# A change to a kernel

A Trainium2 kernel in raw Bass. Each change is traced through the code before it is run; then its result is given, and at the end why.

## The inputs

From the reference program:

~~~python
kernel_name = 'mk_gnn_resnorm_d4_gnn_r8_202e2d'
~~~

The reference program's inputs, by name, type and shape:

~~~text
x: float32 [256, 768]
src: int32 [4096]
dst: int32 [4096]
edge_type_3: int32 [4096]
L0_gnn_query_embs: float32 [8, 64, 768]
L0_gnn_W_rel1: float32 [3, 768, 768]
L0_gnn_W_root1: float32 [768, 768]
L0_gnn_b1: float32 [768]
L0_gnn_W_rel2: float32 [3, 768, 768]
L0_gnn_W_root2: float32 [768, 768]
L0_gnn_b2: float32 [768]
L0_gnn_Wg: float32 [768, 1536]
L0_gnn_bg: float32 [768]
L0_gnn_Wq: float32 [768, 1536]
L0_gnn_bq: float32 [768]
L1_gnn_W1: float32 [768, 768]
L1_gnn_b1: float32 [768]
L1_gnn_W2: float32 [768, 768]
L1_gnn_b2: float32 [768]
L2_gnn_W: float32 [768, 768]
L2_gnn_b: float32 [768]
L3_gnn_W1: float32 [3, 768, 768]
L3_gnn_q1: float32 [768, 4]
L3_gnn_k1: float32 [768, 4]
L3_gnn_b1: float32 [768]
L3_gnn_W2: float32 [3, 768, 768]
L3_gnn_q2: float32 [768, 1]
L3_gnn_k2: float32 [768, 1]
L3_gnn_b2: float32 [768]
~~~

## The kernel

This version passes the check below. Parts that the changes do not touch are left out, as marked.

~~~python
from contextlib import ExitStack
import concourse.bass as bass
from concourse import mybir
P = 128
N = 256
NM = N // P
F = 768
FC = F // P
FH = F // 2
E = 4096
EC = E // P
R = 3
B = 8
NB = N // B
L = 64
LH = 32
NJ = 4
JS = NB // NJ
STEPS = B * JS
HEADS = (4, 1)
BANKS = 8
RAW = 3
RING = FC
HOT = 4
ATT = 4
LAG = 3
CHUNKS = (slice(0, 512), slice(512, 2 * F))
REDS = STEPS + LAG
BIG = 1e30
EPS = 1e-5
EPS_Z = 1e-16
SLOPE = 0.2
ALU = mybir.AluOpType
ACT = mybir.ActivationFunctionType
AX = mybir.AxisListType
# ... lines 36 to 40 left out
WEIGHTS = ["WgT_q"]
GATE_AT = []
# ... lines 43 to 49 left out
BY_POOL = [WEIGHTS.index(_n) for _n in ("WgT_q", "W1_1", "W2_0")]
def plan_tiles():
# ... lines 52 to 77 left out
    for k in range(2):
# ... lines 79 to 82 left out
        if k == 0:
            t += [(("att", m, h), "V") for m in range(NM) for h in range(2)]
            t += [(("hT", c), "S") for c in range(FC)]
        else:
            t += [(("out", 3, m, h), "V") for m in range(NM) for h in range(2)]
    return t
TILES = plan_tiles()
NUMBER = {name: i for i, (name, _) in enumerate(TILES)}
KIND = dict(TILES)
DRAINS = {name: sum((e == "A") == (KIND[name] == "A") for _, e in TILES[:i + 1]) for name, i in NUMBER.items()}
HIGHS = {name: sum(e == "S" for _, e in TILES[:i + 1]) for name, i in NUMBER.items()}
def build(nc, a, out):
    ctx = ExitStack()
    with ctx:
        def sem(name):
            return ctx.enter_context(nc.semaphore(name))
        def sb(name, shape, dt=F32, stack=ctx):
            return stack.enter_context(nc.sbuf_tensor(name, shape, dt))
        raw = sb("weight_raw", [P, RAW, F])
        Wr = sb("weight_split", [P, RING, 2, F], F32R)
        HA = sb("colsA", [P, 2, FC, N], F32R)
        HB = sb("colsB", [P, 2, FC, N], F32R)
        QX = sb("qi_cols", [P, 2, FC, N], F32R)
        TY = sb("y_rows", [P, NM, F])
        Hf = sb("h_cols", [P, FC, N])
        Acnt = sb("edge_counts", [P, NM, R, N])
# ... lines 109 to 114 left out
        qk = [sb(f"qk{k}", [P, FC, 2 * HEADS[k]]) for k in range(2)]
        qks = [sb(f"qk_split{k}", [P, FC, 2, 2 * HEADS[k]], F32R) for k in range(2)]
        fold = [sb(f"fold{k}", [4 * HEADS[k], 2 * HEADS[k]]) for k in range(2)]
        wqk = [sb(f"wqk{k}", [P, 2, FC, R * 2 * HEADS[k]], F32R) for k in range(2)]
        QN = sb("q_of_node", [P, NM, R * 2 * HEADS[0]])
        KT = window[0:R * 2 * HEADS[0], :]
# ... lines 121 to 147 left out
        with ExitStack() as stage:
            sb("moving_stays_1", [P, B, 2, F], F32R, stage)
            Y = sb("products", [P, 2, NM, R, F], F32R, stage)
        with ExitStack() as stage:
            U = sb("edge_scores", [P, NM, HEADS[0], R, N], F32, stage)
            PT = sb("edge_weights_T", [P, NM, HEADS[0], R, N], F32, stage)
# ... lines 154 to 159 left out
        def flat(t):
            return t[:, :, :].rearrange("p c n -> p (c n)")
# ... lines 162 to 173 left out
        ps = ctx.enter_context(nc.psum_tensor("ps", [P, BANKS, 512], F32))
        gsum = [ps[:, 3 * i:3 * i + 3, :].rearrange("p b n -> p (b n)") for i in range(2)]
        gqi = [ps[:, 6 + h, 0:FH] for h in range(2)]
        def psum(name, width, parts=P):
            return ps[0:parts, NUMBER[name] % BANKS, 0:width]
        tile_full = sem("tile_full")
        drained = {"A": sem("drained_by_act"), "V": sem("drained_by_dve")}
        raw_in = [sem(f"raw_in{s}") for s in range(RAW)]
        high_made = sem("high_made")
        low_by_pool = sem("low_by_pool")
        low_by_dve = sem("low_by_dve")
        chunks_used = sem("chunks_used")
        tile_high = sem("tile_high")
        ints_in = sem("ints_in")
# ... lines 188 to 207 left out
        prods_summed = sem("prods_summed")
# ... lines 209 to 218 left out
        AFTER = {"h0": 0, "gate0": FC, "h1": 2 * FC, "gcn": 3 * FC}
        th_ready = sem("th_ready")
        gate_scaled = sem("gate_scaled")
        gate_added = sem("gate_added")
# ... lines 223 to 239 left out
        def wait_drained(eng, *names):
            most = {}
            for name in names:
                e = "A" if KIND[name] == "A" else "V"
                most[e] = max(most.get(e, 0), DRAINS[name])
            for e, n in most.items():
                eng.wait_ge(drained[e], n)
        def wait_split(eng, n):
            i = (n - 1) // FC
            same = sum((k in BY_POOL) == (i in BY_POOL) for k in range(i))
            eng.wait_ge(low_by_pool if i in BY_POOL else low_by_dve, same * FC + (n - 1) % FC + 1)
        def wait_full(eng, name):
            eng.wait_ge(tile_full, NUMBER[name] + 1)
        def place_hg(queue, m):
            for q in range(B // NM):
                b = m * (B // NM) + q
                for part in range(2):
                    rows = hg[q * NB:(q + 1) * NB, part, m, :].bitcast(F32)
                    queue.dma_start(Mt[(2 + part) * LH:(3 + part) * LH, b, :, :].bitcast(F32),
                                    rows.unsqueeze(1).broadcast_to([NB, 2, F])).then_inc(hg_in[b], 16)
        @block.sync
        def _(sp):
            for k, name in enumerate(("dst", "src", "etype")):
                sp.dma_start(idx[:, k, :], a[name].rearrange("(p c) -> p c", p=P)).then_inc(ints_in, 16)
            loaded = [0]
            def load_until(i, chunk=0):
                while loaded[0] < min(i * FC + chunk, len(WEIGHTS) * FC):
                    j = loaded[0]
                    if j >= RAW:
                        wait_split(sp, j - RAW + 1)
                    w = a[WEIGHTS[j // FC]].rearrange("(c p) n -> p c n", p=P)
                    sp.dma_start(raw[:, j % RAW, :], w[:, j % FC, :]).then_inc(raw_in[j % RAW], 16)
                    loaded[0] += 1
            qT_rows = a["qT"].rearrange("(c p) n -> p c n", p=P)
            sp.dma_start(q_raw[:, :, :], qT_rows).then_inc(q_in, 16)
            load_until(0, RAW)
            sp.dma_start(x_raw[:, :, :], a["xT"].rearrange("(c p) n -> p c n", p=P)).then_inc(x_in, 16)
            sp.dma_start(bg_raw[:, :], a["bg"]).then_inc(small_in, 16)
            sp.dma_start(bcol[:, :, :], a["bias_cols"]).then_inc(small_in, 16)
            for k in range(2):
                sp.dma_start(qk[k][:, :, :], a[f"qk{k}"]).then_inc(small_in, 16)
            q_rows = a["q"].rearrange("(b h l) f -> b l h f", h=2, l=LH)
            def place_q(g, b, u):
                for n in range(NJ):
                    sp.dma_start(qrep[n * LH:(n + 1) * LH, u, :, :],
                                 q_rows[bass.ds(b, 1), :, :, :].rearrange("o l h f -> (o l) h f")).then_inc(
                        qrep_in[u], 16)
            for g in range(2):
                load_until(GATE_AT[g] - 1, RAW - 1)
                wait_drained(sp, ("agg", g, FC - 1))
                for u in range(2):
                    place_q(g, u, u)
                load_until(GATE_AT[g], RAW - 1)
                for m in range(NM):
                    wait_drained(sp, ("hg", g, m, 1))
                    place_hg(sp, m)
                load_until(GATE_AT[g], 2 * RAW - 1)
                with sp.Fori(1, B // 2) as i2:
                    for u in range(2):
                        sp.wait_ge(prod_ready, i2 * (4 * JS) + (4 + 2 * (STEPS * g + JS * (u - 1))))
                        place_q(g, i2 * 2 + u, u)
            load_until(GATE_AT[1] + 3, RAW - 1)
            sp.wait_ge(gate_added, FC + 1)
            sp.dma_start(xrows[:, :, :], a["x"].rearrange("(m p) f -> p m f", p=P)).then_inc(x_rows_in, 16)
            for k in range(2):
                sp.dma_start(brow[:, k, :], a[f"brow{k}"].partition_broadcast(P)).then_inc(brow_in, 16)
            load_until(WEIGHTS.index("gcn3"))
            sp.wait_ge(xplus_ready, 1)
            sp.dma_start(brow[:, 0, :], a["brow2"].partition_broadcast(P)).then_inc(brow_in, 16)
            load_until(WEIGHTS.index("W1_0"), RAW)
            sp.wait_ge(xplus_ready, 2)
            sp.dma_start(brow[:, 1, :], a["brow3"].partition_broadcast(P)).then_inc(bias1_in, 16)
            load_until(len(WEIGHTS))
            for m in range(NM):
                sp.wait_ge(x_ready, 2 * (NM * 3 + m + 1))
                sp.dma_start(out[m * P:(m + 1) * P, :], xrows[:, m, :]).then_inc(out_done, 16)
            sp.wait_ge(out_done, 16 * NM)
        @block.gpsimd
        def _(pool):
# ... lines 319 to 332 left out
            for k in range(2):
                c = slice(3 * k, 3 * k + 3)
                pool.tensor_tensor(qT[1][:, c, :], q_raw[:, c, :], qT[0][:, c, :], ALU.subtract).then_inc(q_split, 1)
                pool.wait_ge(q_split, k + 1)
            def split_weight(i):
                for c in range(FC):
                    j = i * FC + c
                    pool.wait_ge(high_made, j + 1)
                    pool.tensor_tensor(Wr[:, c, 1, :], raw[:, j % RAW, :], Wr[:, c, 0, :], ALU.subtract).then_inc(
                        low_by_pool, 1)
                    wait_split(pool, j + 1)
            split_weight(BY_POOL[0])
            pool.wait_ge(bg_high, 1)
            pool.tensor_tensor(bg[:, 1, :], bg_raw[:, :], bg[:, 0, :], ALU.subtract).then_inc(bg_split, 1)
            pool.wait_ge(bg_split, 1)
            pool.wait_ge(x_high, 1)
            pool.tensor_tensor(HB[:, 1, :, :], x_raw[:, :, :], HB[:, 0, :, :], ALU.subtract).then_inc(x_split, 1)
            wait_drained(pool, ("qg", 3, 1))
            wait_full(pool, ("AgT", 1))
# ... lines 352 to 359 left out
            for g in range(2):
# ... lines 361 to 370 left out
                pool.wait_ge(tanh_ready, FC * (g + 1))
                pool.tensor_tensor(thT, thT, Hf[:, :, :], ALU.subtract).then_inc(th_ready, 1)
                for c in range(FC):
                    pool.wait_ge(gate_scaled, FC * g + c + 1)
                    pool.tensor_tensor(alpha[:, c, :], alpha[:, c, :], Hf[:, c, :], ALU.add).then_inc(gate_added, 1)
            for k in range(3):
                pool.wait_ge(x_ready, 2 * NM * (k + 1))
                pool.wait_ge(brow_in, 16 * (2 if k < 2 else 3))
                for m in range(NM):
                    ins = pool.tensor_tensor(xplus[:, m, :], xrows[:, m, :], brow[:, k % 2, :], ALU.add)
# ... lines 381 to 385 left out
        def _(pe):
            weight = [0]
            def product(out, x, y, start, stop):
                pe.matmul(out, x[0], y[0], start=start, stop=False, skip_group_check=True)
                pe.matmul(out, x[0], y[1], start=False, stop=False, skip_group_check=True)
                return pe.matmul(out, x[1], y[0], start=False, stop=stop, skip_group_check=True)
            def parts(t, *at):
                return [t[(slice(None), part) + at] for part in range(2)]
            def acquire(name):
                i = NUMBER[name]
                if i >= BANKS:
                    wait_drained(pe, TILES[i - BANKS][0])
            def stream(name, groups, operands, ready=None, first=True, last=True):
                i = weight[0]
                assert WEIGHTS[i] == name, (WEIGHTS[i], name)
                weight[0] += 1
                for n, group in enumerate(groups):
                    for c in range(FC):
                        if n == 0:
                            if ready is not None:
                                ready(c)
                            wait_split(pe, FC * i + c + 1)
                        for tile, out in group:
                            if c == 0 and first:
                                acquire(tile)
                            x, y = operands(tile, c, [Wr[:, c, 0, :], Wr[:, c, 1, :]])
                            mm = product(out, x, y, first and c == 0, last and c == FC - 1)
                            if last and c == FC - 1:
                                mm.then_inc(tile_full, 1)
                        if n == len(groups) - 1 and not (last and c == FC - 1):
                            mm.then_inc(chunks_used, 1)
                if last:
                    pe.drain().then_inc(chunks_used, 1)
            def rows_product(name, tiles, cols, ready=None, first=True, by_rows=False):
                tiles = [(t, psum(t, FH)) for t in tiles]
                groups = [tiles[:2], tiles[2:]] if by_rows else [tiles]
                stream(name, groups,
                       lambda t, c, w: (cols(c, t[-2]), [p[:, t[-1] * FH:(t[-1] + 1) * FH] for p in w]), ready,
                       first)
            def cols_product(name, tiles, x, ready=None, first=True, last=True, by_tile=False):
                tiles = [(t, psum(t, N)) for t in tiles]
                stream(name, [[t] for t in tiles] if by_tile else [tiles],
                       lambda t, c, w: ([p[:, t[-1] * P:(t[-1] + 1) * P] for p in w], parts(x, c)), ready, first, last)
            def of(t):
                return lambda c, m: parts(t, c, slice(m * P, (m + 1) * P))
            def four(*name):
                return [name + (m, h) for m in range(NM) for h in range(2)]
            def six(*name):
                return [name + (c,) for c in range(FC)]
            def after(what):
                return lambda c: pe.wait_ge(cols_out, AFTER[what] + c + 1)
            def qk_rows(k, r):
                C = 2 * HEADS[k]
                i = weight[0]
                assert WEIGHTS[i] == f"W{k + 1}T_{r}"
                weight[0] += 1
                for c in range(FC):
                    wait_split(pe, FC * i + c + 1)
                    for h in range(2):
                        t, f = ("wq", k, r, h), slice(h * FH, (h + 1) * FH)
                        if c == 0:
                            acquire(t)
                        pe.matmul(psum(t, FH, 2 * C), qks[k][:, c, :, :].rearrange("p a c -> p (a c)"),
                                  Wr[:, c, 0, f], start=(c == 0), stop=False, skip_group_check=True)
                        mm = pe.matmul(psum(t, FH, C), qks[k][:, c, 0, :], Wr[:, c, 1, f],
                                       start=False, stop=(c == FC - 1), skip_group_check=True)
                        if c == FC - 1:
                            mm.then_inc(tile_full, 1)
                    if c < FC - 1:
                        mm.then_inc(chunks_used, 1)
                pe.drain().then_inc(chunks_used, 1)
            def qk_transposes(k):
                C = 2 * HEADS[k]
                acquire(("wqk", k))
                wait_drained(pe, ("wq", k, R - 1, 0), ("wq", k, R - 1, 1))
                for r in range(R):
                    for c in range(FC):
                        o = c * R * C + r * C
                        mm = pe.matmul(psum(("wqk", k), 512)[:, o:o + C], wq_rows[r][0:2 * C, c * P:(c + 1) * P],
                                       fold[k][:, :], start=True, stop=True)
                mm.then_inc(tile_full, 1)
            def graph_transposes():
# ... lines 468 to 482 left out
            def edge_chunk(c, u, first, last):
                pe.wait_ge(hot_ready, c + 1)
                for m in range(NM):
                    for h in range(2):
                        mm = pe.matmul(psum(("A", m, h), FH), hot[u][:, F + m * P:F + (m + 1) * P],
                                       hot[u][:, h * FH:(h + 1) * FH], start=first, stop=last,
                                       skip_group_check=True)
                mm.then_inc(hot_used, 1)
                return mm
# ... lines 492 to 512 left out
            for g in range(2):
# ... lines 514 to 530 left out
                def gate_sum(i, k):
                    if k % JS == 0:
                        pe.wait_ge(hg_placed, i * (B // NM) + (B * g + k // JS + 1))
                    for n in range(3):
                        if n < 2:
                            pe.wait_ge(prod_ready, i * STEPS + (2 * (STEPS * g + k) + 1 + n))
                        mm = pe.matmul(gsum[k % 2][:, n * 512:(n + 1) * 512], sel[:, k % JS, :],
                                       Mt_graph[:, bass.ds(i * (B // NM) + k // JS, 1), n * 512:(n + 1) * 512],
                                       start=True, stop=True)
                        if n != 1:
                            mm.then_inc(sum_ready, 1)
                def gate_reduce(k, added):
                    pe.wait_ge(halves_added, added)
                    z = P - NJ - k * NJ
                    for h in range(2):
                        mm = pe.matmul(gqi[h], window[:, z:z + P], att[:, k % ATT, 0, h * FH:(h + 1) * FH],
                                       start=(k == 0), stop=(k == STEPS // NM - 1), skip_group_check=True)
                    mm.then_inc(prods_summed, 1)
                wait_drained(pe, ("wq", g, R - 1, 0), ("wqk", g))
                pe.wait_ge(sel_made, 4)
# ... lines 551 to 568 left out
                cols_product("WqT_h", six("alpha", g), HA, last=False)
                cols_product("WqT_q", six("alpha", g), QX, lambda c: wait_drained(pe, ("qiT", g, c)), first=False,
                             by_tile=(g == 1))
            for h in range(2):
                pe.wait_ge(gate_added, FC + (h + 1) * (FC // 2))
                for m in range(NM):
                    acquire(("out", 0, m, h))
# ... lines 576 to 579 left out
            def to_cols(tiles, rows, ready):
                for m in range(NM):
                    for t in tiles:
                        c = t[-1]
                        if m == 0:
                            acquire(t)
                        if c % (FC // 2) == 0:
                            ready(m, c // (FC // 2))
                        mm = pe.transpose(psum(t, N)[:, m * P:(m + 1) * P], rows[:, m, c * P:(c + 1) * P], ident[:, :])
                        if m == NM - 1:
                            mm.then_inc(tile_full, 1)
            def x_to_cols(k):
                to_cols(six("xT", k), xrows, lambda m, h: pe.wait_ge(x_ready, 2 * (NM * k + m) + h + 1))
            def x_chunk(k):
                return lambda c: wait_drained(pe, ("xT", k, c))
# ... lines 595 to 625 left out
            for k in range(2):
                H, C = HEADS[k], 2 * HEADS[k]
                x = (HB, HA)[k]
                acquire(("KT", k))
                for c in range(FC):
                    wait_drained(pe, ("hT", c) if k else ("xT", 2, c))
                    mm = product(psum(("KT", k), N, R * C), parts(wqk[k], c), parts(x, c), c == 0, c == FC - 1)
                mm.then_inc(tile_full, 1)
# ... lines 634 to 661 left out
                for m in range(NM):
                    for h in range(2):
                        name = ("att", m, h) if k == 0 else ("out", 3, m, h)
                        acquire(name)
                        D = F // H if k == 0 else FH
                        for e in range(FH // D):
                            head = (2 * h + e) if k == 0 else 0
                            f0 = h * FH + e * D
                            for n in range(R * NM):
# ... lines 671 to 675 left out
                if k == 0:
                    to_cols([("hT", c) for c in range(FC)], yrows,
                            lambda m, h: pe.wait_ge(elu_rows, m + 1) if h == 0 else None)
        @block.scalar
        def _(act):
            def drain_copy(name, dst, src):
                wait_full(act, name)
                act.activation(dst, src, ACT.Copy).then_inc(drained["A"], 1)
            split = [0, 0]
            def split_to(i, chunk=0):
                for j in range(split[0], min(i * FC + chunk, len(WEIGHTS) * FC)):
                    act.wait_ge(raw_in[j % RAW], 16 * (j // RAW + 1))
                    if j >= RING:
                        act.wait_ge(chunks_used, j - RING + 1)
                    act.activation(Wr[:, j % RING, 0, :], raw[:, j % RAW, :], ACT.Copy).then_inc(high_made, 1)
                    split[0] = j + 1
            def split_ahead(chunk=FC - 1):
                split[1] += 1
                split_to(split[1], chunk)
            def warm(function):
                act.activation(scratch[:, :], epsc[:, :], function)
            def split_high(name, dst, src):
                wait_full(act, name)
                act.activation(dst, src, ACT.Copy).then_inc(tile_high, 1)
            def four(*name):
                return [name + (m, h) for m in range(NM) for h in range(2)]
            act.wait_ge(q_in, 16)
            for k in range(2):
                c = slice(3 * k, 3 * k + 3)
                act.activation(qT[0][:, c, :], q_raw[:, c, :], ACT.Copy).then_inc(q_high, 1)
            split_to(1)
            act.wait_ge(small_in, 16 * 4)
            act.activation(bg[:, 0, :], bg_raw[:, :], ACT.Copy).then_inc(bg_high, 1)
            act.wait_ge(x_in, 16)
            act.activation(HB[:, 0, :, :], x_raw[:, :, :], ACT.Copy).then_inc(x_high, 1)
            for m in range(NM):
                drain_copy(("A", m, 0), Acnt[:, m, :, :].rearrange("p r n -> p (r n)")[:, 0:FH], psum(("A", m, 0), FH))
# ... lines 713 to 718 left out
            for g in range(2):
                def drain_qk(r):
                    drain_copy(("wq", g, r, 0), wq_rows[r][0:4 * HEADS[g], 0:FH], psum(("wq", g, r, 0), FH, 4 * HEADS[g]))
                for r in range(R):
                    if r < R - 1:
                        split_ahead()
                        drain_qk(r)
                    if g == 0 and r == 0:
# ... lines 727 to 729 left out
                        act.wait_ge(qg_placed, 16 * 8)
                    split_ahead()
                    for t in four("Y", g, r):
                        split_high(t, Y[:, 0, t[-2], r, t[-1] * FH:(t[-1] + 1) * FH], psum(t, FH))
                if g == 0:
                    act.wait_ge(small_in, 16 * 4)
                split_ahead()
                for c in range(FC):
                    wait_full(act, ("agg", g, c))
                    act.activation(Hf[:, c, :], psum(("agg", g, c), N), ACT.Relu,
                                   bias=bcol[:, g, c:c + 1]).then_inc(drained["A"], 1)
                split_ahead()
                for t in four("hg", g):
                    split_high(t, hg[:, 0, t[-2], t[-1] * FH:(t[-1] + 1) * FH], psum(t, FH))
                split_to(GATE_AT[g], RAW - 1)
                drain_qk(R - 1)
                split_high(("wqk", g), wqk[g][:, 0, :, :].rearrange("p c n -> p (c n)"),
                           psum(("wqk", g), FC * R * 2 * HEADS[g]))
                warm(ACT.Sigmoid)
                def sigmoids(first, end):
                    with act.Fori(first // 2, end // 2) as i:
                        for k in range(2):
                            for n in range(2):
                                act.wait_ge(sum_ready, i * 4 + (2 * STEPS * g + 2 * k + n + 1))
                                v = gsum[k][:, CHUNKS[n]]
                                act.activation(v, v, ACT.Sigmoid).then_inc(sig_ready, 1)
                def drain_qi(m):
                    act.wait_ge(prods_summed, REDS * g + LAG + STEPS // NM * (m + 1))
                    for h in range(2):
                        ins = act.activation(yrows[:, m, h * FH:(h + 1) * FH], gqi[h], ACT.Copy)
                    ins.then_inc(qi_rows, 1)
                half = STEPS // NM + LAG + 1
# ... lines 762 to 764 left out
                drain_qi(1)
                for c in range(FC):
                    wait_full(act, ("qiT", g, c))
                    act.activation(thT[:, c, :], psum(("qiT", g, c), N), ACT.Tanh).then_inc(tanh_ready, 1)
                    split_high(("qiT", g, c), QX[:, 0, c, :], psum(("qiT", g, c), N))
                split_ahead(FC)
                split_ahead()
                split_ahead()
                for c in range(FC):
                    wait_full(act, ("alpha", g, c))
                    act.activation(alpha[:, c, :], psum(("alpha", g, c), N), ACT.Sigmoid,
                                   bias=bcol[:, 2, c:c + 1]).then_inc(drained["A"], 1)
            def layer_norm_std(k):
                warm(ACT.Sqrt)
                for m in range(NM):
                    act.wait_ge(var_ready, NM * k + m + 1)
                    act.activation(mv[:, m, 2:3], mv[:, m, 1:2], ACT.Sqrt, bias=epsc[:, :]).then_inc(std_ready, 1)
            def drain_x(k):
                for c in range(FC):
                    split_high(("xT", k, c), HB[:, 0, c, :], psum(("xT", k, c), N))
            def drain_gcn(k, slot):
                split_ahead()
                for t in four("Yg", k):
                    split_high(t, Yg[:, 0, slot, t[-2], t[-1] * FH:(t[-1] + 1) * FH], psum(t, FH))
            act.wait_ge(const_made, 9)
            layer_norm_std(0)
            drain_x(0)
            drain_gcn(0, 0)
            for c in range(FC):
                wait_full(act, ("agg", 2, c))
# ... lines 795 to 798 left out
            drain_x(1)
            drain_gcn(2, 0)
            layer_norm_std(2)
            drain_x(2)
            for k in range(2):
                H, C = HEADS[k], 2 * HEADS[k]
                drain_copy(("KT", k), KT[0:R * C, :], psum(("KT", k), N, R * C))
                drain_copy(("QN", k), QN[:, :, 0:R * C], psum(("QN", k), NM * R * C).rearrange("p (m c) -> p m c", m=NM))
                wait_drained(act, ("QN", k))
                for i in range((H * R + 1) // 2):
                    wait_full(act, ("Kb", k, i))
                    for e in range(2 * i, min(2 * i + 2, H * R)):
                        h, r = e // R, e % R
                        ins = act.activation(U[:, 0, h, r, :], psum(("Kb", k, i), 512)[:, (e % 2) * N:(e % 2 + 1) * N],
# ... lines 813 to 815 left out
                def exps(m):
                    act.wait_ge(nmax_ready, NM * k + m + 1)
                    for h in range(H):
                        v = U[:, m, h, :, :].rearrange("p r n -> p (r n)")
                        act.activation(v, v, ACT.Exp, bias=smx[:, m, 1, h:h + 1]).then_inc(e_ready, 1)
                for r in range(R):
                    split_ahead()
                    if r == 0:
                        for m in range(NM):
# ... lines 825 to 840 left out
        def _(dve):
            links = [0]
            def link(ins):
                links[0] += 1
                ins.then_inc(dve_chain, 1)
                dve.wait_ge(dve_chain, links[0])
            def drain_copy(name, dst, src):
                wait_full(dve, name)
                dve.tensor_copy(dst, src).then_inc(drained["V"], 1)
            split = [0, 0]
            def split_to(i, chunk=0):
                for j in range(split[0], min(i * FC + chunk, len(WEIGHTS) * FC)):
                    if j // FC not in BY_POOL:
                        dve.wait_ge(high_made, j + 1)
                        dve.tensor_tensor(Wr[:, j % RING, 1, :], raw[:, j % RAW, :], Wr[:, j % RING, 0, :],
                                          ALU.subtract).then_inc(low_by_dve, 1)
                    split[0] = j + 1
            def split_ahead(chunk=FC - 1):
                split[1] += 1
                split_to(split[1], chunk)
            def split_low(name, dst, src, high):
                dve.wait_ge(tile_high, HIGHS[name])
                dve.tensor_tensor(dst, src, high, ALU.subtract).then_inc(drained["V"], 1)
            def four(*name):
                return [name + (m, h) for m in range(NM) for h in range(2)]
            def half(t):
                return slice(t[-1] * FH, (t[-1] + 1) * FH)
            def split_cols(t, c, src):
                link(dve.tensor_copy(t[:, 0, c, :], src))
                dve.tensor_tensor(t[:, 1, c, :], src, t[:, 0, c, :], ALU.subtract).then_inc(cols_out, 1)
            def split_relu(g):
                for c in range(FC):
                    wait_drained(dve, ("agg", g, c))
                    split_cols(HA, c, Hf[:, c, :])
# ... lines 875 to 881 left out
            def one_hots(c, u, wait):
                if wait:
                    dve.wait_ge(hot_used, c - (HOT - 1))
                dve.tensor_scalar(hot[u][:, 0:F], iota_h[:, :], comb[:, bass.ds(c, 1)], None, ALU.is_equal)
                dve.tensor_scalar(hot[u][:, F:F + N], iota_h[:, 0:N], idxf[:, 0, bass.ds(c, 1)], None,
                                  ALU.is_equal).then_inc(hot_ready, 1)
# ... lines 888 to 925 left out
            for k in range(2):
                C = 2 * HEADS[k]
                link(dve.tensor_copy(qks[k][:, :, 0, :], qk[k][:, :, :]))
                dve.tensor_tensor(qks[k][:, :, 1, :], qk[k][:, :, :], qks[k][:, :, 0, :], ALU.subtract).then_inc(
                    qk_split, 1)
                dve.tensor_tensor(fold[k][:, :], ident[0:2 * C, 0:C], ident[0:2 * C, C:2 * C], ALU.add).then_inc(
# ... lines 932 to 937 left out
            for g in range(2):
                def drain_qk(r):
                    drain_copy(("wq", g, r, 1), wq_rows[r][0:4 * HEADS[g], FH:F], psum(("wq", g, r, 1), FH, 4 * HEADS[g]))
                for r in range(R):
                    if r < R - 1:
                        if (g, r) != (1, 0):
                            split_ahead()
                        drain_qk(r)
                    if g == 0 and r == 0:
# ... lines 947 to 949 left out
                        for s in range(NM):
# ... lines 951 to 953 left out
                            dve.scalar_tensor_tensor(out=AgT[:, 1, s, :], in0=v, scalar=cnt[:, s, 7:8], in1=AgT[:, 0, s, :],
                                                     op0=ALU.mult, op1=ALU.subtract).then_inc(drained["V"], 1)
                    split_ahead()
                    for t in four("Y", g, r):
                        split_low(t, Y[:, 1, t[-2], r, half(t)], psum(t, FH), Y[:, 0, t[-2], r, half(t)])
                split_ahead()
                split_relu(g)
                split_ahead()
                for t in four("hg", g):
                    split_low(t, hg[:, 1, t[-2], half(t)], psum(t, FH), hg[:, 0, t[-2], half(t)])
                split_to(GATE_AT[g], RAW - 1)
                drain_qk(R - 1)
                v = [wqk[g][:, part, :, :].rearrange("p c n -> p (c n)") for part in range(2)]
                split_low(("wqk", g), v[1], psum(("wqk", g), FC * R * 2 * HEADS[g]), v[0])
                with dve.Fori(0, B // 2) as i2:
                    for k in range(2 * JS):
                        u = k // JS
                        if k % JS == 0:
                            dve.wait_ge(qrep_in[u], i2 * (16 * NJ) + 16 * NJ * (B // 2 * g + 1))
                        dve.wait_ge(prods_summed, i2 * (2 * JS) + (REDS * g + k))
                        for n in range(2):
                            dve.wait_ge(sig_ready, i2 * (4 * JS) + (2 * (STEPS * g + k) + n + 1))
                            dve.tensor_tensor(att_flat[k % ATT][:, CHUNKS[n]], gsum[k % 2][:, CHUNKS[n]],
                                              qrep_flat[u][:, CHUNKS[n]], ALU.mult).then_inc(prod_ready, 1)
                for c in range(FC):
                    split_low(("qiT", g, c), QX[:, 1, c, :], psum(("qiT", g, c), N), QX[:, 0, c, :])
                split_ahead(FC)
                split_ahead()
                split_ahead()
                dve.wait_ge(th_ready, g + 1)
                for c in range(FC):
                    wait_drained(dve, ("alpha", g, c))
                    dve.tensor_tensor(alpha[:, c, :], alpha[:, c, :], thT[:, c, :], ALU.mult).then_inc(gate_scaled, 1)
                if g == 0:
                    for c in range(FC):
                        dve.wait_ge(gate_added, c + 1)
                        split_cols(HB, c, alpha[:, c, :])
                        split_to(split[1] + 1, min(c + 1, FC - 1))
                    split[1] += 1
            def normalise(k, tiles, add):
                def statistics(t):
                    m, h = t[-2:]
                    wait_drained(dve, t)
                    ins = dve.bn_stats(stat[:, m, h, :], y_half(m, h))
                    if h == 1:
                        link(ins)
                        dve.bn_aggr(mv[:, m, 0:2], stat[:, m, :, :]).then_inc(var_ready, 1)
                for n, t in enumerate(tiles):
                    m, h = t[-2:]
                    wait_full(dve, t)
                    add(m, h, psum(t, FH)).then_inc(drained["V"], 1)
                    if n > 0:
                        statistics(tiles[n - 1])
                statistics(tiles[-1])
                for m in range(NM):
                    dve.wait_ge(std_ready, NM * k + m + 1)
                    link(dve.reciprocal(mv[:, m, 3:4], mv[:, m, 2:3]))
                    for h in range(2):
                        f = slice(h * FH, (h + 1) * FH)
                        dve.tensor_scalar(xrows[:, m, f], yrows[:, m, f], mv[:, m, 0:1], mv[:, m, 3:4], ALU.subtract,
                                          ALU.mult).then_inc(x_ready, 1)
            def y_half(m, h):
                return yrows[:, m, h * FH:(h + 1) * FH]
            def drain_x(k):
                for c in range(FC):
                    split_low(("xT", k, c), HB[:, 1, c, :], psum(("xT", k, c), N), HB[:, 0, c, :])
            def drain_gcn(k, slot):
                split_ahead()
                for t in four("Yg", k):
                    split_low(t, Yg[:, 1, slot, t[-2], half(t)], psum(t, FH), Yg[:, 0, slot, t[-2], half(t)])
            def residual(k):
                x = xrows if k == 0 else xplus
                normalise(k, [t for t, _ in TILES if t[:2] == ("out", k)], lambda m, h, tile: dve.tensor_tensor(
                    y_half(m, h), tile, x[:, m, h * FH:(h + 1) * FH], ALU.add))
            dve.wait_ge(x_rows_in, 16)
            residual(0)
# ... lines 1030 to 1037 left out
            drain_gcn(2, 0)
            dve.wait_ge(xplus_ready, 2)
            residual(2)
            drain_x(2)
            for k in range(2):
                H, C = HEADS[k], 2 * HEADS[k]
                split_ahead()
                wait_drained(dve, ("QN", k))
                kb = (H * R + 1) // 2
                for i in range(kb):
                    dve.wait_ge(u_ready, k * ((HEADS[0] * R + 1) // 2) + i + 1)
                    for e in range(2 * i, min(2 * i + 2, H * R)):
                        h, r = e // R, e % R
                        ins = dve.tensor_scalar(U[:, 1, h, r, :], psum(("Kb", k, i), 512)[:, (e % 2) * N:(e % 2 + 1) * N],
                                                QN[:, 1, r * C + h:r * C + h + 1], None, ALU.add)
                    ins.then_inc(drained["V"], 1)
                wait_drained(dve, ("Kb", k, kb - 1))
                for m in range(NM):
                    v = U[:, m, 0:H, :, :].rearrange("p h r n -> p (h r n)")
                    link(dve.scalar_tensor_tensor(out=v, in0=v, scalar=SLOPE, in1=v, op0=ALU.mult, op1=ALU.max))
                    for h in range(H):
                        v = U[:, m, h, :, :].rearrange("p r n -> p (r n)")
                        ins = dve.tensor_tensor_reduce(v, v, hide[:, m, :, :].rearrange("p r n -> p (r n)"), 1.0,
                                                       -3e38, ALU.add, ALU.max, smx[:, m, 0, h:h + 1])
# ... lines 1062 to 1073 left out
                for _ in range(2):
                    split_ahead()
                for m in range(NM):
                    for h in range(H):
                        drain_copy(("PT", k, m, h, 1), PT[:, 1, h, :, m * P:(m + 1) * P],
                                   psum(("PT", k, m, h, 1), FH).rearrange("p (r n) -> p r n", r=R))
                if k == 0:
                    D = F // H
                    dve.wait_ge(bias1_in, 16)
                    for m in range(NM):
# ... lines 1084 to 1094 left out
                        t = yrows[:, m, :]
                        dve.tensor_scalar(elu_m[:, m, :], t, 0.0, None, ALU.min).then_inc(elu_min, 1)
                        link(dve.tensor_scalar(t, t, 0.0, -1.0, ALU.max, ALU.add))
                        dve.wait_ge(elu_exp, m + 1)
# ... lines 1099 to 1106 left out
def kernel(**inputs):
# ... lines 1108 to 1111 left out
    def cols(w):
        return np.ascontiguousarray(np.transpose(w))
    def chunks(v):
        return np.ascontiguousarray(np.swapaxes(v.reshape(FC, P, -1), 0, 1))
# ... lines 1116 to 1137 left out
    a = {k: nc.dram_tensor(f"in_{k}", x.shape, mb.dt.from_np(x.dtype), kind="ExternalInput").ap()
         for k, x in arrays.items()}
    out = nc.dram_tensor("out_x", (N, F), mb.dt.float32, kind="ExternalOutput").ap()
# ... lines 1141 to 1144 left out
~~~

## The check

Each version is built for the chip and then run in the instruction-level simulator with its race detector on. The run must end, and the outputs must be finite and agree with the reference within bounds. A version can fail by a data race, a semaphore race, a deadlock, NaN or inf, wrong values, a read of memory that it has not written, or a refusal by the build. The simulator fills memory that was never written with NaN and refuses most reads of bytes that still belong to an earlier tile.

## Change 1, to the kernel above

~~~diff
--- before.py
+++ after.py
@@ -19,8 +19,7 @@
 STEPS = B * JS
 HEADS = (4, 1)
 BANKS = 8
-RAW = 3
-RING = FC
+RING = 7
 HOT = 4
 ATT = 4
 LAG = 3
@@ -98,8 +97,10 @@
             return ctx.enter_context(nc.semaphore(name))
         def sb(name, shape, dt=F32, stack=ctx):
             return stack.enter_context(nc.sbuf_tensor(name, shape, dt))
-        raw = sb("weight_raw", [P, RAW, F])
-        Wr = sb("weight_split", [P, RING, 2, F], F32R)
+        Wh = sb("weight_high", [P, RING, F], F32R)
+        with ExitStack() as stage:
+            raw = sb("weight_raw", [P, RING, F], F32, stage)
+        Wl = sb("weight_low", [P, RING, F], F32R)
         HA = sb("colsA", [P, 2, FC, N], F32R)
         HB = sb("colsB", [P, 2, FC, N], F32R)
         QX = sb("qi_cols", [P, 2, FC, N], F32R)
@@ -178,7 +179,7 @@
             return ps[0:parts, NUMBER[name] % BANKS, 0:width]
         tile_full = sem("tile_full")
         drained = {"A": sem("drained_by_act"), "V": sem("drained_by_dve")}
-        raw_in = [sem(f"raw_in{s}") for s in range(RAW)]
+        raw_in = [sem(f"raw_in{s}") for s in range(RING)]
         high_made = sem("high_made")
         low_by_pool = sem("low_by_pool")
         low_by_dve = sem("low_by_dve")
@@ -265,14 +266,14 @@
             def load_until(i, chunk=0):
                 while loaded[0] < min(i * FC + chunk, len(WEIGHTS) * FC):
                     j = loaded[0]
-                    if j >= RAW:
-                        wait_split(sp, j - RAW + 1)
+                    if j >= RING:
+                        sp.wait_ge(chunks_used, j - RING + 1)
                     w = a[WEIGHTS[j // FC]].rearrange("(c p) n -> p c n", p=P)
-                    sp.dma_start(raw[:, j % RAW, :], w[:, j % FC, :]).then_inc(raw_in[j % RAW], 16)
+                    sp.dma_start(raw[:, j % RING, :], w[:, j % FC, :]).then_inc(raw_in[j % RING], 16)
                     loaded[0] += 1
             qT_rows = a["qT"].rearrange("(c p) n -> p c n", p=P)
             sp.dma_start(q_raw[:, :, :], qT_rows).then_inc(q_in, 16)
-            load_until(0, RAW)
+            load_until(1, 1)
             sp.dma_start(x_raw[:, :, :], a["xT"].rearrange("(c p) n -> p c n", p=P)).then_inc(x_in, 16)
             sp.dma_start(bg_raw[:, :], a["bg"]).then_inc(small_in, 16)
             sp.dma_start(bcol[:, :, :], a["bias_cols"]).then_inc(small_in, 16)
@@ -285,28 +286,27 @@
                                  q_rows[bass.ds(b, 1), :, :, :].rearrange("o l h f -> (o l) h f")).then_inc(
                         qrep_in[u], 16)
             for g in range(2):
-                load_until(GATE_AT[g] - 1, RAW - 1)
+                load_until(GATE_AT[g] - 1, 1)
                 wait_drained(sp, ("agg", g, FC - 1))
                 for u in range(2):
                     place_q(g, u, u)
-                load_until(GATE_AT[g], RAW - 1)
+                load_until(GATE_AT[g], 1)
                 for m in range(NM):
                     wait_drained(sp, ("hg", g, m, 1))
                     place_hg(sp, m)
-                load_until(GATE_AT[g], 2 * RAW - 1)
+                load_until(GATE_AT[g] + 1, 1)
                 with sp.Fori(1, B // 2) as i2:
                     for u in range(2):
                         sp.wait_ge(prod_ready, i2 * (4 * JS) + (4 + 2 * (STEPS * g + JS * (u - 1))))
                         place_q(g, i2 * 2 + u, u)
-            load_until(GATE_AT[1] + 3, RAW - 1)
-            sp.wait_ge(gate_added, FC + 1)
+            sp.wait_ge(prods_summed, 2 * REDS)
             sp.dma_start(xrows[:, :, :], a["x"].rearrange("(m p) f -> p m f", p=P)).then_inc(x_rows_in, 16)
             for k in range(2):
                 sp.dma_start(brow[:, k, :], a[f"brow{k}"].partition_broadcast(P)).then_inc(brow_in, 16)
             load_until(WEIGHTS.index("gcn3"))
             sp.wait_ge(xplus_ready, 1)
             sp.dma_start(brow[:, 0, :], a["brow2"].partition_broadcast(P)).then_inc(brow_in, 16)
-            load_until(WEIGHTS.index("W1_0"), RAW)
+            load_until(WEIGHTS.index("W1_0"), 1)
             sp.wait_ge(xplus_ready, 2)
             sp.dma_start(brow[:, 1, :], a["brow3"].partition_broadcast(P)).then_inc(bias1_in, 16)
             load_until(len(WEIGHTS))
@@ -338,7 +338,8 @@
                 for c in range(FC):
                     j = i * FC + c
                     pool.wait_ge(high_made, j + 1)
-                    pool.tensor_tensor(Wr[:, c, 1, :], raw[:, j % RAW, :], Wr[:, c, 0, :], ALU.subtract).then_inc(
+                    s = j % RING
+                    pool.tensor_tensor(Wl[:, s, :], raw[:, s, :], Wh[:, s, :], ALU.subtract).then_inc(
                         low_by_pool, 1)
                     wait_split(pool, j + 1)
             split_weight(BY_POOL[0])
@@ -408,7 +409,7 @@
                         for tile, out in group:
                             if c == 0 and first:
                                 acquire(tile)
-                            x, y = operands(tile, c, [Wr[:, c, 0, :], Wr[:, c, 1, :]])
+                            x, y = operands(tile, c, [t[:, (FC * i + c) % RING, :] for t in (Wh, Wl)])
                             mm = product(out, x, y, first and c == 0, last and c == FC - 1)
                             if last and c == FC - 1:
                                 mm.then_inc(tile_full, 1)
@@ -446,8 +447,8 @@
                         if c == 0:
                             acquire(t)
                         pe.matmul(psum(t, FH, 2 * C), qks[k][:, c, :, :].rearrange("p a c -> p (a c)"),
-                                  Wr[:, c, 0, f], start=(c == 0), stop=False, skip_group_check=True)
-                        mm = pe.matmul(psum(t, FH, C), qks[k][:, c, 0, :], Wr[:, c, 1, f],
+                                  Wh[:, (FC * i + c) % RING, f], start=(c == 0), stop=False, skip_group_check=True)
+                        mm = pe.matmul(psum(t, FH, C), qks[k][:, c, 0, :], Wl[:, (FC * i + c) % RING, f],
                                        start=False, stop=(c == FC - 1), skip_group_check=True)
                         if c == FC - 1:
                             mm.then_inc(tile_full, 1)
@@ -684,12 +685,10 @@
             split = [0, 0]
             def split_to(i, chunk=0):
                 for j in range(split[0], min(i * FC + chunk, len(WEIGHTS) * FC)):
-                    act.wait_ge(raw_in[j % RAW], 16 * (j // RAW + 1))
-                    if j >= RING:
-                        act.wait_ge(chunks_used, j - RING + 1)
-                    act.activation(Wr[:, j % RING, 0, :], raw[:, j % RAW, :], ACT.Copy).then_inc(high_made, 1)
+                    act.wait_ge(raw_in[j % RING], 16 * (j // RING + 1))
+                    act.activation(Wh[:, j % RING, :], raw[:, j % RING, :], ACT.Copy).then_inc(high_made, 1)
                     split[0] = j + 1
-            def split_ahead(chunk=FC - 1):
+            def split_ahead(chunk=FC - 2):
                 split[1] += 1
                 split_to(split[1], chunk)
             def warm(function):
@@ -741,7 +740,7 @@
                 split_ahead()
                 for t in four("hg", g):
                     split_high(t, hg[:, 0, t[-2], t[-1] * FH:(t[-1] + 1) * FH], psum(t, FH))
-                split_to(GATE_AT[g], RAW - 1)
+                split_to(GATE_AT[g])
                 drain_qk(R - 1)
                 split_high(("wqk", g), wqk[g][:, 0, :, :].rearrange("p c n -> p (c n)"),
                            psum(("wqk", g), FC * R * 2 * HEADS[g]))
@@ -768,12 +767,15 @@
                     act.activation(thT[:, c, :], psum(("qiT", g, c), N), ACT.Tanh).then_inc(tanh_ready, 1)
                     split_high(("qiT", g, c), QX[:, 0, c, :], psum(("qiT", g, c), N))
                 split_ahead(FC)
-                split_ahead()
-                split_ahead()
+                split_ahead(FC)
+                if g == 0:
+                    split_ahead()
                 for c in range(FC):
                     wait_full(act, ("alpha", g, c))
                     act.activation(alpha[:, c, :], psum(("alpha", g, c), N), ACT.Sigmoid,
                                    bias=bcol[:, 2, c:c + 1]).then_inc(drained["A"], 1)
+                if g == 1:
+                    split_ahead()
             def layer_norm_std(k):
                 warm(ACT.Sqrt)
                 for m in range(NM):
@@ -783,8 +785,10 @@
                 for c in range(FC):
                     split_high(("xT", k, c), HB[:, 0, c, :], psum(("xT", k, c), N))
             def drain_gcn(k, slot):
-                split_ahead()
+                split_to(split[1] + 1)
                 for t in four("Yg", k):
+                    if t[-2:] == (1, 0):
+                        split_ahead(3)
                     split_high(t, Yg[:, 0, slot, t[-2], t[-1] * FH:(t[-1] + 1) * FH], psum(t, FH))
             act.wait_ge(const_made, 9)
             layer_norm_std(0)
@@ -802,6 +806,7 @@
             drain_x(2)
             for k in range(2):
                 H, C = HEADS[k], 2 * HEADS[k]
+                split_to(split[1] + 1)
                 drain_copy(("KT", k), KT[0:R * C, :], psum(("KT", k), N, R * C))
                 drain_copy(("QN", k), QN[:, :, 0:R * C], psum(("QN", k), NM * R * C).rearrange("p (m c) -> p m c", m=NM))
                 wait_drained(act, ("QN", k))
@@ -852,10 +857,10 @@
                 for j in range(split[0], min(i * FC + chunk, len(WEIGHTS) * FC)):
                     if j // FC not in BY_POOL:
                         dve.wait_ge(high_made, j + 1)
-                        dve.tensor_tensor(Wr[:, j % RING, 1, :], raw[:, j % RAW, :], Wr[:, j % RING, 0, :],
-                                          ALU.subtract).then_inc(low_by_dve, 1)
+                        s = j % RING
+                        dve.tensor_tensor(Wl[:, s, :], raw[:, s, :], Wh[:, s, :], ALU.subtract).then_inc(low_by_dve, 1)
                     split[0] = j + 1
-            def split_ahead(chunk=FC - 1):
+            def split_ahead(chunk=FC - 2):
                 split[1] += 1
                 split_to(split[1], chunk)
             def split_low(name, dst, src, high):
@@ -961,7 +966,7 @@
                 split_ahead()
                 for t in four("hg", g):
                     split_low(t, hg[:, 1, t[-2], half(t)], psum(t, FH), hg[:, 0, t[-2], half(t)])
-                split_to(GATE_AT[g], RAW - 1)
+                split_to(GATE_AT[g])
                 drain_qk(R - 1)
                 v = [wqk[g][:, part, :, :].rearrange("p c n -> p (c n)") for part in range(2)]
                 split_low(("wqk", g), v[1], psum(("wqk", g), FC * R * 2 * HEADS[g]), v[0])
@@ -978,8 +983,9 @@
                 for c in range(FC):
                     split_low(("qiT", g, c), QX[:, 1, c, :], psum(("qiT", g, c), N), QX[:, 0, c, :])
                 split_ahead(FC)
-                split_ahead()
-                split_ahead()
+                split_ahead(FC)
+                if g == 0:
+                    split_ahead()
                 dve.wait_ge(th_ready, g + 1)
                 for c in range(FC):
                     wait_drained(dve, ("alpha", g, c))
@@ -988,8 +994,10 @@
                     for c in range(FC):
                         dve.wait_ge(gate_added, c + 1)
                         split_cols(HB, c, alpha[:, c, :])
-                        split_to(split[1] + 1, min(c + 1, FC - 1))
+                        split_to(split[1] + 1, min(c + 1, FC - 2))
                     split[1] += 1
+                else:
+                    split_ahead()
             def normalise(k, tiles, add):
                 def statistics(t):
                     m, h = t[-2:]
@@ -1018,8 +1026,10 @@
                 for c in range(FC):
                     split_low(("xT", k, c), HB[:, 1, c, :], psum(("xT", k, c), N), HB[:, 0, c, :])
             def drain_gcn(k, slot):
-                split_ahead()
+                split_to(split[1] + 1)
                 for t in four("Yg", k):
+                    if t[-2:] == (1, 0):
+                        split_ahead(3)
                     split_low(t, Yg[:, 1, slot, t[-2], half(t)], psum(t, FH), Yg[:, 0, slot, t[-2], half(t)])
             def residual(k):
                 x = xrows if k == 0 else xplus
@@ -1041,7 +1051,7 @@
             drain_x(2)
             for k in range(2):
                 H, C = HEADS[k], 2 * HEADS[k]
-                split_ahead()
+                split_to(split[1] + 1)
                 wait_drained(dve, ("QN", k))
                 kb = (H * R + 1) // 2
                 for i in range(kb):
@@ -1052,6 +1062,7 @@
                                                 QN[:, 1, r * C + h:r * C + h + 1], None, ALU.add)
                     ins.then_inc(drained["V"], 1)
                 wait_drained(dve, ("Kb", k, kb - 1))
+                split_ahead()
                 for m in range(NM):
                     v = U[:, m, 0:H, :, :].rearrange("p h r n -> p (h r n)")
                     link(dve.scalar_tensor_tensor(out=v, in0=v, scalar=SLOPE, in1=v, op0=ALU.mult, op1=ALU.max))
~~~

### Trace

1. The hunks in order.
   - Constants: `RAW` goes, `RING` becomes 7.
   - Allocation: `Wr` and a 3-slot `raw` become `Wh`, a staged `raw` and `Wl`, each `[P, 7, F]`.
   - `raw_in` has 7 semaphores.
   - SP: loads wait on `chunks_used`, prefetch points move, and the `x` load waits on `prods_summed` instead of `gate_added`.
   - Pool: the low part goes to `Wl[:, s, :]`.
   - PE: `stream` and `qk_rows` index `(FC * i + c) % RING`.
   - ScalarE and VectorE: `split_ahead` defaults to `FC - 2`; split points move around the gate, `drain_gcn` and the `KT` section.

2. Space and aliasing. Old bytes per partition: 3·3072 + 6·6144 = 46080. New: 7·3072·2 = 43008, so it shrinks. `raw` closes with its `stage` before `Wl` is entered, so both occupy the same 21504 bytes, slot s on slot s. Does `Wl[s] = raw[s] - Wh[s]` destroy its source? Both are 4-byte, with the same slice, so each element is read and then replaced at its own address. The Trainium skill gives `tensor_tensor` no 2-port mode and warns about partial overlap, which this is not. On Pool each core keeps its own partitions, so the same holds there. `raw` is F32 and `Wl` F32R, like the earlier raw-to-low pair.

3. Does anything still need `raw` after it becomes low? Readers are ScalarE's copy into `Wh` and the subtract. The subtract waits `high_made >= j + 1`, incremented by that copy. For j = 7: slot 0, `high_made >= 8`, so the copy has finished reading. No third reader is printed.

4. Slot reuse. SP loads j after `chunks_used >= j - RING + 1`. For j = 7 that is 1: chunk 0 is used. For j = 13 it is 7: chunk 6, slot 6. The old ScalarE wait `chunks_used` is removed. Does the write to `Wh[:, j % RING, :]` still follow PE's reads? ScalarE waits `raw_in[j % RING] >= 16 * (j // RING + 1)`; for j = 7 that is 32, which only the load issued after `chunks_used >= 1` can supply. The order passes through the DMA.

5. Is `chunks_used` one per chunk and late enough? Chunks 0 to 4 increment on the last matmul of the last group; chunk 5 by `pe.drain()`, or by the matmul when `last=False`. PE matmuls complete in order. Two loads never share a `raw_in[s]` in flight, since the second needs the first consumed by PE. Low counters still count six per weight, and `wait_split` does not use `RING`.

6. PE indices: weight i = 1, c = 0 gives j = 6, slot 6; c = 1 gives slot 0. Writers use `j % RING`, with Pool's `s = j % RING`. The lambdas slice 2-D views as before.

7. Deadlock from split points. Old `split_ahead` at s ended with j = 6s+4, needing `chunks_used` 6s-1. The new one ends with j = 6s+3, needing 6s-3: weaker. Every full weight is still full at the same call, since neither 4 nor 5 extra chunks complete weight s. Nothing waiting for a full tile loses its last chunk.

8. Gate, with G = `GATE_AT[g]`. `split_to(G)` finishes weights below G; dropping two extra chunks starves no printed reader. SP's `load_until(G + 1, 1)` ends with j = 6G+6, needing 6G used. Is weight G-1 consumed before the loop? PE waits for `("wq", g, R - 1, 0)` and `("wqk", g)` before the gate, and ScalarE reaches that drain after `split_to(G)`, whose chunks SP loads earlier. The remaining `place_q` calls are therefore not blocked in a cycle.

9. After the gate, `split_ahead(FC)` at s = G needs 6G-1 used; the second needs 6G+5, five chunks of `WqT_h`. That stream is one group over six alpha tiles, and the older tiles are drained by the preceding `qiT` work. For g = 1, `WqT_q` is `by_tile` and frees chunks only in its last group; the third split comes after the alpha drains, which is safe. For g = 0 VectorE at column c needs at most c chunks of the next weight used, with c+1 columns ready: at least one fewer than before.

10. SP at the second gate has loaded only to 6(G+1)+1. Waiting on `gate_added` there would starve `WqT_q`; `prods_summed >= 2 * REDS` does not depend on it. `REDS = STEPS + LAG` per gate matches the bases of VectorE and ScalarE, so the final reduce supplies it. Could the earlier writes into `xrows` and `brow` hit live bytes? Their allocation lines are left out. The wait covers the last product's read of `qrep` and the reduce's read of `att`; no printed line puts `thT` or `alpha` under them. That stays a residual risk.

11. `drain_gcn`: `split_to(s + 1)` needs 6s-1 used. Before tile (1, 0), `split_ahead(3)` ends with j = 6s+8, needing 6s+2. By then both m = 0 tiles are drained, so a row-grouped stream can enter its second group and free chunks. `gcn_rows` is partly left out, so its exact grouping is not claimed.

12. `KT` section: `split_to(s + 1)` on ScalarE needs five chunks of the previous weight, whose tiles it has already drained. VectorE's matching call is fed by it. VectorE makes one split plus two, ScalarE three in the `r` loop: both advance by 3. Weight `W1_1` is Pool's, so VectorE's new call after `Kb` skips those chunks. Before brow2, SP's last load j = 6·gcn3-1 needs 6·gcn3-7 used, which does not depend on that bias.

13. Weighing. No certain fault was found. The riskiest new access is the DMA into `raw` bytes that hold `Wl`; `sp.wait_ge(chunks_used, j - RING + 1)` closes it. The remaining doubt is the earlier `xrows`/`brow` load over unseen placement, a possible data race, and behind it a stall at a hidden split point. The forecast is a pass.

Verdict before the run: it passes the check (chance of passing: 79 in 100).

### Result

The version passed the check.

## Why change 1 passed

A near version deadlocked:

~~~text
DeadlockException: Deadlock detected!
simulate(): machine quiescent with 28 timeline(s) still parked — deadlock:
  core 0 I-1713: parked on SemWait { wait: SyncWait { sync_type: semaphore, id: 112, ant_name: Some("low_by_dve"), wait_mode: sem_ge_imm, wait_value: Some(47), wait_reg: None }, receive_overhead_ns: 29 }
  core 0 I-200: parked on SemWait { wait: SyncWait { sync_type: semaphore, id: 113, ant_name: Some("chunks_used"), wait_mode: sem_ge_imm, wait_value: Some(53), wait_reg: None }, receive_overhead_ns: 0 }
[cut]
~~~

From that version to this one:

~~~diff
--- before.py
+++ after.py
@@ -741,4 +741,5 @@
                 for t in four("hg", g):
                     split_high(t, hg[:, 0, t[-2], t[-1] * FH:(t[-1] + 1) * FH], psum(t, FH))
+                split_to(GATE_AT[g])
                 drain_qk(R - 1)
                 split_high(("wqk", g), wqk[g][:, 0, :, :].rearrange("p c n -> p (c n)"),
@@ -966,4 +967,5 @@
                 for t in four("hg", g):
                     split_low(t, hg[:, 1, t[-2], half(t)], psum(t, FH), hg[:, 0, t[-2], half(t)])
+                split_to(GATE_AT[g])
                 drain_qk(R - 1)
                 v = [wqk[g][:, part, :, :].rearrange("p c n -> p (c n)") for part in range(2)]
~~~

The schedule of weight splits is the delicate place. `split_ahead(chunk=FC - 2)` stops after four chunks of the next weight. `drain_qk(R - 1)` then waits for tiles that `qk_rows` fills only after all six chunks. `split_to(GATE_AT[g])`, placed before that drain on ScalarE and VectorE, supplies the last two.

The near version lacks exactly those two calls. Its wait for `low_by_dve` 47 decodes through `wait_split` as 7·6 + 5, the fifth chunk of a weight with seven VectorE weights before it: the first chunk past the four. If one Pool weight precedes, that is chunk j = 52, so `chunks_used` stays at 52. The other parked wait, 53, fits the load of j = 59, since 59 - 7 + 1 = 53. The message names no engines, so likely these are PE and SP. The two drains wait for the full tile, PE waits for the low part, and neither splitting engine moves on. The rule, that an in-order engine must make a chunk before waiting on its product, comes from the code.

`raw` and `Wl` share bytes. The load waits for `chunks_used`, and the ScalarE write waits for that load through `raw_in`, so reuse is ordered.

The trace in hindsight. Step 8 decided it: it placed ScalarE's drain after `split_to(G)`, the line the near version lacks. Step 7 gave the four-chunk reach, 6s+3, and step 4 closed slot reuse.

The recounts hold: 46080 and 43008 bytes, 6s-3, 6G+5, 6s+2.

Step 10 left the `xrows` and `brow` placement open because the allocation lines are left out. Step 11 rested on left-out `rows_product` calls for its row-grouped stream, and steps 9 and 12 assumed earlier tiles drained. The pass settles these doubts for the simulator: no race or stall was reported. A chip run is not run.

To carry over. When a prefetch depth in a shared weight ring is shortened, check at each wait for a finished tile that the same in-order engine has already issued its share of every chunk that tile needs.
